# A change to a kernel

A Trainium2 kernel in raw Bass. Each change is traced through the code before it is run; then its result is given, and at the end why.

## The inputs

From the reference program:

~~~python
kernel_name = 'mk_vit_tower_postln_d1_tok_img1024_r4_1ee1a2'
~~~

The reference program's inputs, by name, type and shape:

~~~text
x: float32 [64, 3, 96, 96]
L0_tok_W: float32 [256, 768]
L0_tok_b: float32 [256]
L0_tok_cls_token: float32 [1, 1, 256]
L0_tok_pos_enc: float32 [1, 37, 256]
L0_attn_W_in: float32 [1024, 256]
L0_attn_conv_w: float32 [512, 1, 4]
L0_attn_conv_b: float32 [512]
L0_attn_W_x: float32 [33, 512]
L0_attn_W_dt: float32 [512, 1]
L0_attn_b_dt: float32 [512]
L0_attn_A_log: float32 [512, 16]
L0_attn_D_param: float32 [512]
L0_attn_W_out: float32 [256, 512]
L0_ffn_gate_w: float32 [32, 256]
L0_ffn_expert_gate: float32 [32, 128, 256]
L0_ffn_expert_up: float32 [32, 128, 256]
L0_ffn_expert_down: float32 [32, 256, 128]
L0_ffn_shared_gate_w: float32 [128, 256]
L0_ffn_shared_up_w: float32 [128, 256]
L0_ffn_shared_down_w: float32 [256, 128]
~~~

## The kernel

This version passes the check below. Parts that the changes do not touch are left out, as marked.

~~~python
from contextlib import ExitStack
import concourse.bass as bass
from concourse import mybir
F32 = mybir.dt.float32
BF16 = mybir.dt.bfloat16
ALU = mybir.AluOpType
ACT = mybir.ActivationFunctionType
AX = mybir.AxisListType
P = 128
IMAGES, CHANNELS, SIDE, PATCH = 64, 3, 96, 16
GRID = SIDE // PATCH
PATCHES = GRID * GRID
TOKENS = PATCHES + 1
FEATS = CHANNELS * PATCH * PATCH
DM, DI, STATES, TAPS = 256, 512, 16, 4
EXPERTS, TOPK, GROUPS, TOPG, HID = 32, 8, 8, 4, 128
PER_GROUP = EXPERTS // GROUPS
TI = 6
TILES = -(-IMAGES // TI)
N = TI * TOKENS
NB = N // 2
NP = TI * PATCHES
KF, KM, KI = FEATS // P, DM // P, DI // P
# ... lines 24 to 36 stand in the diff
        def ps(name):
            return ctx.enter_context(nc.psum_tensor(name, [P, 512], F32))
        def sem(name):
            return ctx.enter_context(nc.semaphore(name))
        tokw = sb("tokw", [P, KF, DM])
        inw = sb("inw", [P, KM, 2 * DI])
        outw = sb("outw", [P, KI, DM])
        gatew = sb("gatew", [P, KM, EXPERTS])
        sharedw = sb("sharedw", [P, WCOLS])
        xw_raw = sb("xw_raw", [P, KI, 1 + ROWS])
        xw = sb("xw", [P, KI, 3, ROWS])
        dtw = sb("dtw", [P, KI, P])
# ... lines 49 to 53 left out
        dt_scale = sb("dt_scale", [P, KI])
# ... lines 55 to 59 left out
        ident = sb("ident", [P, P])
        diag_d = sb("diag_d", [P, KI, P])
        averager = sb("averager", [P, P])
        sel = sb("sel", [SPLIT, ROWS, P], BF16)
        one_col = sb("one_col", [P, 1])
        eps_col = sb("eps_col", [P, 1])
# ... lines 66 to 68 left out
        h0 = sb("h0", [P, KM, N])
# ... lines 70 to 73 left out
        x2 = sb("x2", [P, KI, N])
        z2 = sb("z2", [P, KI, N])
        delta = sb("delta", [P, KI, N])
        soft = sb("soft", [P, KI, N])
        small = sb("small", [P, KI, N])
        series = sb("series", [P, KI, N])
        du = sb("du", [P, KI, N])
        bc_rows = sb("bc_rows", [SPLIT, N], BF16)
        w_rows = sb("w_rows", [SPLIT, N], BF16)
        rest = sb("rest", [SPLIT, N])
        mid = sb("mid", [SPLIT, N], BF16)
        decay = [sb(f"decay{q}", [P, KI * TI, TOKENS]) for q in range(2)]
        drive = [sb(f"drive{q}", [P, KI, N]) for q in range(2)]
        state = [sb(f"state{q}", [P, KI, N]) for q in range(2)]
        read = [sb(f"read{q}", [P, KI, N]) for q in range(2)]
        gated = sb("gated", [P, KI, N])
        r1 = sb("r1", [P, KM, N])
        r2 = sb("r2", [P, KM, N])
        centred = sb("centred", [P, KM, N])
        squared = sb("squared", [P, KM, N])
        rough = sb("rough", [P, N])
# ... lines 95 to 100 stand in the diff
        gsum = sb("gsum", [NB, 2, GROUPS + 8 - TOPG])
        gtop = sb("gtop", [NB, 2, 8])
        glist = sb("glist", [NB, 2, 8])
        gleft = sb("gleft", [NB, 2, GROUPS + 8 - TOPG])
        gmask = sb("gmask", [NB, 2, GROUPS])
        masked = sb("masked", [NB, 2, EXPERTS])
        etop = sb("etop", [NB, 2, 8])
        eleft = sb("eleft", [NB, 2, EXPERTS])
        wsel = sb("wsel", [NB, 2, EXPERTS])
# ... lines 110 to 116 stand in the diff
        hidw = [sb(f"hidw{q}", [P, 2, N]) for q in range(2)]
        tanh_s = sb("tanh_s", [P, N])
        act_s = sb("act_s", [P, N])
        hid_s = sb("hid_s", [P, N])
        Y = [ps("Y0"), ps("Y1")]
        GUt = ctx.enter_context(nc.psum_tensor("GU", [P, 2, 512], F32))
        GU = [GUt[:, 0, :], GUt[:, 1, :]]
        BC = [ps("BC0"), ps("BC1")]
        O = ps("O")
        W = ps("W")
        def two(bank):
            return bank[:, 0:2 * N].rearrange("p (c n) -> p c n", c=2)
# ... lines 129 to 143 left out
        z2_done = sem("z2_done")
        dt_done = sem("dt_done")
        rows_done = sem("rows_done")
        split_step = sem("split_step")
        soft_step = sem("soft_step")
# ... lines 149 to 151 left out
        delta_done = sem("delta_done")
        du_done = sem("du_done")
        y_init = sem("y_init")
        bc_done = sem("bc_done")
        decay_done = sem("decay_done")
        drive_done = sem("drive_done")
        decay_free = sem("decay_free")
        bc_free = sem("bc_free")
# ... lines 160 to 173 stand in the diff
        route_gate = sem("route_gate")
        w3_turned = sem("w3_turned")
        shared_gu = sem("shared_gu")
# ... lines 177 to 183 stand in the diff
        gu_free = sem("gu_free")
        wb_done = sem("wb_done")
        wb_free = sem("wb_free")
        hidw_free = sem("hidw_free")
        out_sent = sem("out_sent")
        LOADS = [(tokw, w_tok), (inw, w_in), (outw, w_out), (gatew, gate_w), (sharedw, shared), (xw_raw, w_x),
                 (posb, pos), (tokb, b_tok), (clsb, cls_tok), (convw, conv_w), (convb, conv_b),
                 (dt_scale, w_dt), (dt_bias, b_dt), (alog, a_log), (dpar, d_par)]
        CONSTS_POOL = 3
        CONV_OPS = KI * (TAPS - 1)
# ... lines 194 to 206 stand in the diff
            sp.sem_inc(out_sent, 16)
# ... lines 208 to 228 stand in the diff
            nc.gpsimd.memset(ident[:], 0.0).then_inc(consts_pool, 1)
            nc.gpsimd.memset(sel[:], 0.0).then_inc(consts_pool, 1)
            pool.wait_ge(consts_pool, 2)
            nc.gpsimd.affine_select(out=ident[:], in_=ident[:], compare_op=ALU.not_equal, fill=1.0, base=0,
                                    pattern=[[-1, P]], channel_multiplier=1).then_inc(consts_pool, 1)
            for part in range(3):
                nc.gpsimd.affine_select(out=sel[:], in_=sel[:], compare_op=ALU.not_equal, fill=1.0,
                                        base=-ROWS * part, pattern=[[-1, ROWS], [0, P]],
# ... lines 237 to 239 left out
            for q in range(2):
                nc.gpsimd.memset(decay[q][:], 0.0).then_inc(consts_pool, 1)
            nc.gpsimd.memset(glist[:], -2.0).then_inc(consts_pool, 1)
            nc.gpsimd.memset(gsum[:], -2.0).then_inc(consts_pool, 1)
        CONSTS_POOL = 11
        @block.tensor
# ... lines 246 to 261 stand in the diff
                    for k in range(KM):
                        mm = nc.tensor.matmul(bank[:, (c % 2) * N:(c % 2 + 1) * N], inw[:, k, c * P:(c + 1) * P],
# ... lines 264 to 383 stand in the diff
            nc.scalar.activation(aexp[:], alog[:], ACT.Exp).then_inc(aexp_done, 1)
            act.wait_ge(consts_dve, 1)
# ... lines 386 to 392 stand in the diff
                        src = Y[b][:, (c % 2) * N:(c % 2 + 1) * N]
                        nc.scalar.activation(xpad[:, c, :, TAPS - 1:PADT], src.rearrange("p (a t) -> p a t", a=TI),
# ... lines 395 to 423 stand in the diff
                    last = nc.scalar.activation(
                        decay[q][:, c * TI:(c + 1) * TI, 1:TOKENS],
# ... lines 426 to 460 stand in the diff
            dve.sem_inc(bc_free, 2)
            dve.sem_inc(gu_free, 1)
            dve.sem_inc(wb_free, 1)
            def setup():
# ... lines 465 to 486 left out
                nc.vector.tensor_scalar(rstd[:, 0:1], one_col[:], 1.0, None, ALU.mult).then_inc(setup_done, 1)
            setup()
            def split(no, bank, rows):
                base = SPLITS * no
                nc.vector.tensor_copy(rows[:], bank[0:SPLIT, 0:N]).then_inc(split_step, 1)
                dve.wait_ge(split_step, base + 1)
                nc.vector.tensor_tensor(rest[:], bank[0:SPLIT, 0:N], rows[:], ALU.subtract).then_inc(split_step, 1)
                dve.wait_ge(split_step, base + 2)
                nc.vector.tensor_copy(mid[:], rest[:]).then_inc(split_step, 1)
                dve.wait_ge(split_step, base + 3)
# ... lines 497 to 511 stand in the diff
                            dve.wait_ge(xpad_done, KI * i + c + 1)
                            dve.wait_ge(tap_done, KI * i + c + 1)
                        else:
                            dve.wait_ge(conv_done, CONV_OPS * i + KI * (k - 1) + c + 1)
# ... lines 516 to 529 stand in the diff
                nc.vector.tensor_tensor(small[:], small[:], series[:], ALU.mult).then_inc(softplus_step, 1)
                dve.wait_ge(soft_step, 3 * i + 3)
                nc.vector.tensor_scalar(soft[:], soft[:], ln_small[:], ln_small[:], ALU.max,
                                        ALU.subtract).then_inc(softplus_step, 1)
                dve.wait_ge(softplus_step, 3 * i + 2)
# ... lines 535 to 599 stand in the diff
                    done[0] += 1
                    ins.then_inc(route_step, 1)
                    dve.wait_ge(route_step, ROUTE * i + done[0])
                def gate():
                    dve.sem_inc(route_gate, 1)
# ... lines 605 to 630 left out
                for b in range(2):
                    last = nc.vector.tensor_scalar(w3[:, b], wsel[:, b:b + 1, :].broadcast_to([NB, 3, EXPERTS]),
# ... lines 633 to 663 stand in the diff
    from concourse import mybir as _mybir
# ... lines 665 to 671 left out
    x = x.reshape(TILES, TI, CHANNELS, GRID, PATCH, GRID, PATCH).transpose(0, 2, 4, 6, 1, 3, 5)
    x = x.reshape(TILES, KF, P, NP).transpose(0, 2, 1, 3)
    def expert(gate, up, down):
        e = gate.shape[0]
# ... lines 676 to 681 stand in the diff
        "b_tok": rows(a["L0_tok_b"]),
        "cls_tok": rows(a["L0_tok_cls_token"].reshape(DM)),
# ... lines 684 to 690 left out
        "a_log": rows(a["L0_attn_A_log"]).reshape(P, KI * STATES),
# ... lines 692 to 698 stand in the diff
    arrays, args = {}, []
# ... lines 700 to 708 left out
~~~

## The check

Each version is built for the chip and then run in the instruction-level simulator with its race detector on. The run must end, and the outputs must be finite and agree with the reference within bounds. A version can fail by a data race, a semaphore race, a deadlock, NaN or inf, wrong values, a read of memory that it has not written, or a refusal by the build. The simulator fills memory that was never written with NaN and refuses most reads of bytes that still belong to an earlier tile. The race detector takes semaphore waits and drains, with what follows from them, as order. Queue order serves between TensorE's matmuls and transposes, except in the row-tile case below; on another engine it does not order a compute instruction's write after an earlier compute instruction's read, whatever the distance. It also counts as data races, when nothing orders them, two engines on one PSUM bank and 32-partition quadrant, reads included; two matmuls from different row tiles of one tiling mode into one bank and quadrant; and two Pool instructions in which different Q7 cores both read or both write the same 16 partitions, the cores being counted from each operand's start partition. A wait on an engine's compute instruction covers its earlier compute instructions. Most reads of SBUF or PSUM bytes last written under another tensor's name are refused, padding included.

## Change 1, to the kernel above

~~~diff
--- before.py
+++ after.py
@@ -24,13 +24,16 @@
 PADT = TOKENS + TAPS - 1
 ROWS = 2 * STATES
 SPLIT = 3 * ROWS
-WCOLS = 4 * P + DM
-SLOTS = 4
-PAIRS = STATES // 2
+GCOLS = 4 * P
+WCOLS = GCOLS + DM
+PAIRS = EXPERTS // 2
+EARLY, LATE = 4, 4
+ROUNDS = 4
+SCANS, MIDDLE = STATES // ROUNDS, (PAIRS - EARLY - LATE) // ROUNDS
 EPS = 1e-5
 SMALL = 2.0 ** -11
 def build(nc, x, w_tok, b_tok, cls_tok, pos, w_in, conv_w, conv_b, w_x, w_dt, b_dt, a_log, d_par, w_out,
-          gate_w, experts, shared, out):
+          gate_w, experts_gu, experts_down, shared, out):
     with ExitStack() as ctx:
         def sb(name, shape, dt=F32):
             return ctx.enter_context(nc.sbuf_tensor(name, shape, dt))
@@ -95,6 +98,7 @@
         newton = sb("newton", [P, 2, N])
         rstd = sb("rstd", [P, N])
         h1 = sb("h1", [P, KM, N])
+        h1_next = sb("h1_next", [P, KM, N])
         outb = sb("outb", [P, KM, N])
         ex = sb("ex", [NB, 2, EXPERTS])
         score = sb("score", [NB, 2, EXPERTS])
@@ -110,7 +114,8 @@
         wsum = sb("wsum", [NB, 2])
         winv = sb("winv", [NB, 2])
         w3 = sb("w3", [NB, 2, 3, EXPERTS])
-        expw = [sb(f"expw{k}", [P, WCOLS]) for k in range(SLOTS)]
+        guw = [sb(f"guw{q}", [P, 2, GCOLS]) for q in range(2)]
+        downw = [sb(f"downw{q}", [P, 2, DM]) for q in range(2)]
         tanh_g = sb("tanh_g", [P, 2, N])
         act_g = sb("act_g", [P, 2, N])
         hid = sb("hid", [P, 2, N])
@@ -160,14 +165,10 @@
         read_free = sem("read_free")
         gated_done = sem("gated_done")
         outproj_done = sem("outproj_done")
-        r_done = sem("r_done")
-        mean_done = sem("mean_done")
-        centred_done = sem("centred_done")
-        squared_done = sem("squared_done")
-        var_done = sem("var_done")
-        rough_step = sem("rough_step")
-        newton_step = sem("newton_step")
-        norm_done = sem("norm_done")
+        def norm_sems(of):
+            return {n: sem(f"{of}_{n}") for n in ("sum", "mean", "centred", "squared", "var", "rough", "newton", "done")}
+        mix_norm = norm_sems("mix_norm")
+        out_norm = norm_sems("out_norm")
         logits_done = sem("logits_done")
         ex_done = sem("ex_done")
         route_step = sem("route_step")
@@ -177,7 +178,9 @@
         shared_tanh = sem("shared_tanh")
         shared_step = sem("shared_step")
         shared_down = sem("shared_down")
-        expert_in = [sem(f"expert_in{k}") for k in range(SLOTS)]
+        h1_copied = sem("h1_copied")
+        guw_in = [sem(f"guw_in{q}") for q in range(2)]
+        downw_in = [sem(f"downw_in{q}") for q in range(2)]
         gu_done = sem("gu_done")
         tanh_done = sem("tanh_done")
         act_done = sem("act_done")
@@ -194,13 +197,13 @@
         SPLITS = 4
         ROUTE = 19
         LNS = 2
-        def tiles(eng, tile):
-            tile(0, True, False)
-            with eng.Fori(1, TILES) as i:
-                tile(i, True, True)
-            tile(TILES, False, True)
-        def norm_no(i, which):
-            return 2 * i if which == 0 else 2 * i - 1
+        def periods(eng, period):
+            period(0, True, False, False)
+            period(1, True, True, False)
+            with eng.Fori(2, TILES) as i:
+                period(i, True, True, True)
+            period(TILES, False, True, True)
+            period(TILES + 1, False, False, True)
         block = ctx.enter_context(nc.Block())
         @block.sync
         def _(sp):
@@ -208,21 +211,28 @@
             for to, of in LOADS:
                 sp.dma_start(to[:], of).then_inc(weights_in, 16)
             sp.dma_start(patches[:], x[0]).then_inc(patches_in, 16)
-            def expert_pair(t, p):
-                for k in range(SLOTS):
-                    sp.wait_ge(hidw_free, 2 * (PAIRS * t + p) + k // 2 + 1)
-                    sp.dma_start(expw[k][:], experts[SLOTS * p + k]).then_inc(expert_in[k], 16)
-            def tile(t, more):
+            def pair(t, m, q):
+                sp.wait_ge(gu_done, PAIRS * t + m + 1)
+                sp.dma_start(guw[q][:], experts_gu[m]).then_inc(guw_in[q], 16)
+                sp.wait_ge(hidw_free, PAIRS * t + m + 1)
+                sp.dma_start(downw[q][:], experts_down[m]).then_inc(downw_in[q], 16)
+            def send(t):
+                sp.wait_ge(out_norm["done"], t + 1)
+                sp.dma_start(out[t], outb[:]).then_inc(out_sent, 16)
+            def tile(t, more, before):
                 if more:
                     sp.wait_ge(tok_done, t + 1)
                     sp.dma_start(patches[:], x[t + 1]).then_inc(patches_in, 16)
-                with sp.Fori(0, PAIRS) as p:
-                    expert_pair(t, p)
-                sp.wait_ge(norm_done, 2 * t + 2)
-                sp.dma_start(out[t], outb[:]).then_inc(out_sent, 16)
-            with sp.Fori(0, TILES - 1) as t:
-                tile(t, True)
-            tile(TILES - 1, False)
+                with sp.Fori(0, PAIRS // 2) as p:
+                    for q in range(2):
+                        pair(t, 2 * p + q, q)
+                if before:
+                    send(t - 1)
+            tile(0, True, False)
+            with sp.Fori(1, TILES - 1) as t:
+                tile(t, True, True)
+            tile(TILES - 1, False, True)
+            send(TILES - 1)
             sp.wait_ge(out_sent, 16 * (TILES + 1))
         @block.gpsimd
         def _(pool):
@@ -246,16 +256,18 @@
         def _(pe):
             pe.sem_inc(read_free, 2)
             pe.sem_inc(hidw_free, 2)
+            pe.sem_inc(gu_done, 2)
             pe.wait_ge(weights_in, 16 * len(LOADS))
             pe.wait_ge(consts_pool, CONSTS_POOL)
             pe.wait_ge(setup_done, 1)
-            def prologue(i):
+            def project_patches(i):
                 pe.wait_ge(patches_in, 16 * (i + 1))
                 for m in range(KM):
                     for k in range(KF):
-                        mm = nc.tensor.matmul(GU[0][:, m * NP:(m + 1) * NP], tokw[:, k, m * P:(m + 1) * P],
+                        mm = nc.tensor.matmul(BC[0][:, m * NP:(m + 1) * NP], tokw[:, k, m * P:(m + 1) * P],
                                               patches[:, k, :], start=(k == 0), stop=(k == KF - 1))
                 mm.then_inc(tok_done, 1)
+            def project_in(i):
                 pe.wait_ge(h0_done, i + 1)
                 for c in range(2 * KI):
                     bank = (Y + BC)[c // 2]
@@ -264,120 +276,157 @@
                                               h0[:, k, :], start=(k == 0), stop=(k == KM - 1))
                     if c % 2:
                         mm.then_inc(xz_done, 1)
+            def project_x(i):
                 pe.wait_ge(x2_done, i + 1)
+                pe.wait_ge(z2_done, 2 * i + 2)
                 for c in range(KI):
-                    mm = nc.tensor.matmul(GU[1][:, 0:N], dtw[:, c, :], x2[:, c, :], start=(c == 0), stop=(c == KI - 1))
+                    mm = nc.tensor.matmul(BC[0][:, 0:N], dtw[:, c, :], x2[:, c, :], start=(c == 0), stop=(c == KI - 1))
                 mm.then_inc(dt_done, 1)
                 for c in range(KI):
-                    mm = nc.tensor.matmul(W[0:SPLIT, 0:N], xw[:, c].rearrange("p a b -> p (a b)"), x2[:, c, :],
+                    mm = nc.tensor.matmul(BC[1][0:SPLIT, 0:N], xw[:, c].rearrange("p a b -> p (a b)"), x2[:, c, :],
                                           start=(c == 0), stop=(c == KI - 1))
                 mm.then_inc(rows_done, 1)
                 for c in range(KI):
                     mm = nc.tensor.matmul(Y[c // 2][:, (c % 2) * N:(c % 2 + 1) * N], diag_d[:, c, :], x2[:, c, :],
                                           start=(c % 2 == 0), stop=False, skip_group_check=True)
-                pe.wait_ge(split_step, SPLITS * 2 * i + SPLITS)
-                pe.wait_ge(z2_done, 2 * i + 2)
-            def shared_expert(i, mamba):
-                if mamba:
-                    pe.wait_ge(soft_step, 3 * i + 1)
+            def shared_gate_up(i):
+                pe.wait_ge(h1_copied, i)
                 for g in range(2):
                     for k in range(KM):
-                        mm = nc.tensor.matmul(GU[1][:, g * N:(g + 1) * N], sharedw[:, (2 * g + k) * P:(2 * g + k + 1) * P],
+                        mm = nc.tensor.matmul(GU[g][:, 0:N], sharedw[:, (2 * g + k) * P:(2 * g + k + 1) * P],
                                               h1[:, k, :], start=(k == 0), stop=(k == KM - 1))
                 mm.then_inc(shared_gu, 1)
+            def shared_out(i):
                 pe.wait_ge(shared_step, 2 * (i - 1) + 2)
                 for m in range(KM):
                     mm = nc.tensor.matmul(O[:, m * N:(m + 1) * N], sharedw[:, (4 + m) * P:(5 + m) * P], hid_s[:],
                                           start=(m == 0), stop=False, skip_group_check=True)
-                pe.wait_ge(split_step, SPLITS * 2 * i)
             def spread_bc(i, s, q):
                 pe.wait_ge(bc_free, STATES * i + s + 1)
                 for j in range(2):
                     mm = nc.tensor.matmul(BC[q][:, j * N:(j + 1) * N], sel[:, STATES * j + s, :], bc_rows[:],
                                           start=True, stop=True)
                 mm.then_inc(bc_done, 1)
-            def gate_up(i, p, s, q):
-                pe.wait_ge(gu_free, STATES * (i - 1) + s + 1)
+            def gate_up(i, m, q):
+                pe.wait_ge(gu_free, PAIRS * (i - 1) + m + 1)
+                pe.wait_ge(guw_in[q], 8 * (PAIRS * (i - 1) + m - q) + 16)
                 for j in range(2):
-                    pe.wait_ge(expert_in[2 * q + j], 16 * (PAIRS * (i - 1) + p + 1))
                     for g in range(2):
                         for k in range(KM):
                             mm = nc.tensor.matmul(GU[g][:, j * N:(j + 1) * N],
-                                                  expw[2 * q + j][:, (2 * g + k) * P:(2 * g + k + 1) * P],
+                                                  guw[q][:, j, (2 * g + k) * P:(2 * g + k + 1) * P],
                                                   h1[:, k, :], start=(k == 0), stop=(k == KM - 1))
                 mm.then_inc(gu_done, 1)
-                pe.wait_ge(wb_free, STATES * (i - 1) + s + 1)
+                pe.wait_ge(wb_free, PAIRS * (i - 1) + m + 1)
                 for j in range(2):
-                    mm = nc.tensor.matmul(W[:, j * N:(j + 1) * N], sel[:, 2 * s + j, :], w_rows[:], start=True, stop=True)
+                    mm = nc.tensor.matmul(W[:, j * N:(j + 1) * N], sel[:, 2 * m + j, :], w_rows[:], start=True, stop=True)
                 mm.then_inc(wb_done, 1)
+            def down(i, m, q):
+                pe.wait_ge(wb_free, PAIRS * (i - 1) + m + 2)
+                pe.wait_ge(downw_in[q], 8 * (PAIRS * (i - 1) + m - q) + 16)
+                for j in range(2):
+                    for c in range(KM):
+                        mm = nc.tensor.matmul(O[:, c * N:(c + 1) * N], downw[q][:, j, c * P:(c + 1) * P],
+                                              hidw[q][:, j, :], start=False, stop=False, skip_group_check=True)
+                mm.then_inc(hidw_free, 1)
             def sum_y(i, s, q):
                 pe.wait_ge(bc_free, STATES * i + s + 3)
                 for b in range(2):
                     mm = nc.tensor.matmul(Y[b][:, 0:2 * N], ident[:], read[q][:, 2 * b:2 * b + 2, :].rearrange("p c n -> p (c n)"),
                                           start=False, stop=False, skip_group_check=True)
                 mm.then_inc(read_free, 1)
-            def down(i, s, q):
-                pe.wait_ge(wb_free, STATES * (i - 1) + s + 2)
-                for j in range(2):
-                    for m in range(KM):
-                        mm = nc.tensor.matmul(O[:, m * N:(m + 1) * N], expw[2 * q + j][:, (4 + m) * P:(5 + m) * P],
-                                              hidw[q][:, j, :], start=False, stop=False, skip_group_check=True)
-                mm.then_inc(hidw_free, 1)
-            def norm(no, source):
-                pe.wait_ge(r_done, no + 1)
+            def mean(no, sems, source, bank):
+                pe.wait_ge(sems["sum"], no + 1)
                 for k in range(KM):
-                    mm = nc.tensor.matmul(GU[1][:, 0:N], averager[:], source[:, k, :], start=(k == 0), stop=(k == KM - 1))
-                mm.then_inc(mean_done, 1)
-                pe.wait_ge(squared_done, no + 1)
+                    mm = nc.tensor.matmul(bank[:, 0:N], averager[:], source[:, k, :], start=(k == 0), stop=(k == KM - 1))
+                mm.then_inc(sems["mean"], 1)
+            def variance(no, sems, bank):
+                pe.wait_ge(sems["squared"], no + 1)
                 for k in range(KM):
-                    mm = nc.tensor.matmul(W[:, 0:N], averager[:], squared[:, k, :], start=(k == 0), stop=(k == KM - 1))
-                mm.then_inc(var_done, 1)
-            def tile(i, mamba, moe):
-                if mamba:
-                    prologue(i)
-                if moe:
-                    shared_expert(i, mamba)
-                def first(p, s, q):
-                    if mamba:
-                        spread_bc(i, s, q)
-                    if moe:
-                        gate_up(i, p, s, q)
-                def second(s, q):
-                    if mamba:
-                        sum_y(i, s, q)
-                    if moe:
-                        down(i, s, q)
-                first(0, 0, 0)
-                with pe.Fori(0, PAIRS - 1) as p:
-                    first(p, 2 * p + 1, 1)
-                    second(2 * p, 0)
-                    first(p + 1, 2 * p + 2, 0)
-                    second(2 * p + 1, 1)
-                first(PAIRS - 1, STATES - 1, 1)
-                second(STATES - 2, 0)
-                second(STATES - 1, 1)
-                if moe:
-                    norm(norm_no(i, 1), r2)
-                if mamba:
-                    pe.wait_ge(gated_done, 2 * i + 2)
-                    for m in range(KM):
-                        for c in range(KI):
-                            mm = nc.tensor.matmul(GU[0][:, m * N:(m + 1) * N], outw[:, c, m * P:(m + 1) * P],
-                                                  gated[:, c, :], start=(c == 0), stop=(c == KI - 1))
-                    mm.then_inc(outproj_done, 1)
-                    norm(norm_no(i, 0), r1)
-                    pe.wait_ge(norm_done, norm_no(i, 0) + 1)
-                    for b in range(2):
-                        for k in range(KM):
-                            mm = nc.tensor.matmul(BC[1][0:NB, b * EXPERTS:(b + 1) * EXPERTS], h1[:, k, b * NB:(b + 1) * NB],
-                                                  gatew[:, k, :], start=(k == 0), stop=(k == KM - 1))
-                    mm.then_inc(logits_done, 1)
-                    pe.wait_ge(route_step, ROUTE * (i + 1))
-                    for b in range(2):
-                        mm = nc.tensor.transpose(BC[0][0:SPLIT, b * NB:(b + 1) * NB],
-                                                 w3[:, b].rearrange("p a e -> p (a e)"), ident[0:NB, 0:NB])
-                    mm.then_inc(w3_turned, 1)
-            tiles(pe, tile)
+                    mm = nc.tensor.matmul(bank[:, 0:N], averager[:], squared[:, k, :], start=(k == 0), stop=(k == KM - 1))
+                mm.then_inc(sems["var"], 1)
+            def project_out(i):
+                pe.wait_ge(gated_done, 2 * i + 2)
+                for m in range(KM):
+                    for c in range(KI):
+                        mm = nc.tensor.matmul(BC[0][:, m * N:(m + 1) * N], outw[:, c, m * P:(m + 1) * P],
+                                              gated[:, c, :], start=(c == 0), stop=(c == KI - 1))
+                mm.then_inc(outproj_done, 1)
+            def logits(i):
+                pe.wait_ge(mix_norm["done"], i + 1)
+                for b in range(2):
+                    for k in range(KM):
+                        mm = nc.tensor.matmul(Y[1][0:NB, b * EXPERTS:(b + 1) * EXPERTS], h1_next[:, k, b * NB:(b + 1) * NB],
+                                              gatew[:, k, :], start=(k == 0), stop=(k == KM - 1))
+                mm.then_inc(logits_done, 1)
+            def turn_weights(i):
+                pe.wait_ge(route_step, ROUTE * (i + 1))
+                for b in range(2):
+                    mm = nc.tensor.transpose(BC[0][0:SPLIT, b * NB:(b + 1) * NB],
+                                             w3[:, b].rearrange("p a e -> p (a e)"), ident[0:NB, 0:NB])
+                mm.then_inc(w3_turned, 1)
+            def period(i, mixer, experts, last):
+                def pair(m):
+                    if experts:
+                        gate_up(i, m, m % 2)
+                        if m:
+                            down(i, m - 1, (m - 1) % 2)
+                if experts:
+                    shared_gate_up(i)
+                    pe.wait_ge(split_step, SPLITS * 2 * i)
+                if last:
+                    mean(i - 2, out_norm, r2, Y[0])
+                if mixer:
+                    project_patches(i)
+                pair(0)
+                if experts:
+                    shared_out(i)
+                if last:
+                    variance(i - 2, out_norm, Y[1])
+                if mixer:
+                    if last:
+                        pe.wait_ge(out_norm["done"], i - 1)
+                    project_in(i)
+                pair(1)
+                pair(2)
+                if mixer:
+                    project_x(i)
+                pair(3)
+                if mixer:
+                    pe.wait_ge(split_step, SPLITS * 2 * i + SPLITS)
+                    pe.wait_ge(soft_step, 3 * i + 1)
+                    spread_bc(i, 0, 0)
+                    spread_bc(i, 1, 1)
+                def scan_round(p, final):
+                    for k in range(SCANS):
+                        s, m = SCANS * p + k, EARLY + MIDDLE * p + k // 2
+                        if experts and k % 2 == 0:
+                            gate_up(i, m, k // 2)
+                        if mixer:
+                            if not (final and k >= SCANS - 2):
+                                spread_bc(i, s + 2, k % 2)
+                            sum_y(i, s, k % 2)
+                        if experts and k % 2 == 0:
+                            down(i, m - 1, 1 - k // 2)
+                with pe.Fori(0, ROUNDS - 1) as p:
+                    scan_round(p, False)
+                scan_round(ROUNDS - 1, True)
+                pair(PAIRS - 4)
+                if mixer:
+                    project_out(i)
+                pair(PAIRS - 3)
+                if mixer:
+                    mean(i, mix_norm, r1, BC[1])
+                pair(PAIRS - 2)
+                if mixer:
+                    variance(i, mix_norm, Y[0])
+                    logits(i)
+                pair(PAIRS - 1)
+                if experts:
+                    down(i, PAIRS - 1, 1)
+                if mixer:
+                    turn_weights(i)
+            periods(pe, period)
         @block.scalar
         def _(act):
             act.wait_ge(weights_in, 16 * len(LOADS))
@@ -386,7 +435,7 @@
             nc.scalar.activation(ln_small[:], small_col[:], ACT.Ln, bias=one_col[:]).then_inc(aexp_done, 1)
             act.wait_ge(consts_pool, CONSTS_POOL)
             act.wait_ge(setup_done, 1)
-            def prologue(i):
+            def read_x(i):
                 for b in range(2):
                     act.wait_ge(xz_done, 4 * i + b + 1)
                     for c in range(2 * b, 2 * b + 2):
@@ -395,29 +444,27 @@
                                              ACT.Copy).then_inc(xpad_done, 1)
                         nc.scalar.activation(conv[:, c, :], src, ACT.Identity, scale=convw[:, c, TAPS - 1:TAPS],
                                              bias=convb[:, c:c + 1]).then_inc(tap_done, 1)
+            def tanh_z(i):
                 for b in range(2):
                     act.wait_ge(xz_done, 4 * i + 3 + b)
                     nc.scalar.activation(half_tanh_z[:, 2 * b:2 * b + 2, :], two(BC[b]), ACT.Tanh,
                                          scale=0.5).then_inc(z_tanh, 1)
+            def tanh_conv(i):
                 act.wait_ge(conv_done, CONV_OPS * (i + 1))
                 nc.scalar.activation(half_tanh[:], conv[:], ACT.Tanh, scale=0.5).then_inc(conv_tanh, 1)
+            def softplus(i):
                 act.wait_ge(dt_done, i + 1)
                 for c in range(KI):
-                    nc.scalar.activation(soft[:, c, :], GU[1][:, 0:N], ACT.Abs, scale=dt_scale[:, c:c + 1],
+                    nc.scalar.activation(soft[:, c, :], BC[0][:, 0:N], ACT.Abs, scale=dt_scale[:, c:c + 1],
                                          bias=dt_bias[:, c:c + 1])
-                    last = nc.scalar.activation(delta[:, c, :], GU[1][:, 0:N], ACT.Relu, scale=dt_scale[:, c:c + 1],
+                    last = nc.scalar.activation(delta[:, c, :], BC[0][:, 0:N], ACT.Relu, scale=dt_scale[:, c:c + 1],
                                                 bias=dt_bias[:, c:c + 1])
                 last.then_inc(soft_step, 1)
                 act.wait_ge(soft_step, 3 * i + 1)
                 nc.scalar.activation(soft[:], soft[:], ACT.Exp, scale=-1.0).then_inc(soft_step, 1)
-                act.wait_ge(soft_step, 3 * i + 2)
                 act.wait_ge(small_done, i + 1)
                 nc.scalar.activation(series[:], small[:], ACT.Identity, scale=-0.5, bias=one_col[:]).then_inc(series_done, 1)
                 nc.scalar.activation(soft[:], soft[:], ACT.Ln, bias=one_col[:]).then_inc(soft_step, 1)
-                act.wait_ge(delta_done, i + 1)
-            def shared_expert(i):
-                act.wait_ge(shared_gu, i)
-                nc.scalar.activation(tanh_s[:], GU[1][:, 0:N], ACT.Tanh, scale=0.5).then_inc(shared_tanh, 1)
             def decays(i, s, q):
                 act.wait_ge(decay_free, STATES * i + s + 1)
                 for c in range(KI):
@@ -426,35 +473,63 @@
                         delta[:, c, :].rearrange("p (a t) -> p a t", a=TI)[:, :, 1:TOKENS],
                         ACT.Exp, scale=aneg[:, s, c:c + 1])
                 last.then_inc(decay_done, 1)
-            def tanhs(i, s):
-                act.wait_ge(gu_done, STATES * (i - 1) + s + 1)
+            def tanhs(i, m):
+                act.wait_ge(gu_done, PAIRS * (i - 1) + m + 3)
                 nc.scalar.activation(tanh_g[:], two(GU[0]), ACT.Tanh, scale=0.5).then_inc(tanh_done, 1)
-            def norm(no):
-                act.wait_ge(centred_done, no + 1)
-                nc.scalar.activation(squared[:], centred[:], ACT.Square).then_inc(squared_done, 1)
-                act.wait_ge(var_done, no + 1)
-                nc.scalar.activation(rough[:], W[:, 0:N], ACT.Ln, bias=eps_col[:]).then_inc(rough_step, 1)
-                act.wait_ge(rough_step, 2 * no + 1)
-                nc.scalar.activation(rough[:], rough[:], ACT.Exp, scale=-0.5).then_inc(rough_step, 1)
-            def tile(i, mamba, moe):
-                if mamba:
-                    prologue(i)
-                if moe:
-                    shared_expert(i)
-                with act.Fori(0, PAIRS) as p:
-                    for q in range(2):
-                        if mamba:
-                            decays(i, 2 * p + q, q)
-                        if moe:
-                            tanhs(i, 2 * p + q)
-                if moe:
-                    norm(norm_no(i, 1))
-                if mamba:
-                    norm(norm_no(i, 0))
+            def square(no, sems):
+                act.wait_ge(sems["centred"], no + 1)
+                nc.scalar.activation(squared[:], centred[:], ACT.Square).then_inc(sems["squared"], 1)
+            def rough_rstd(no, sems, bank):
+                act.wait_ge(sems["var"], no + 1)
+                nc.scalar.activation(rough[:], bank[:, 0:N], ACT.Ln, bias=eps_col[:]).then_inc(sems["rough"], 1)
+                act.wait_ge(sems["rough"], 2 * no + 1)
+                nc.scalar.activation(rough[:], rough[:], ACT.Exp, scale=-0.5).then_inc(sems["rough"], 1)
+            def period(i, mixer, experts, last):
+                def pair(m):
+                    if experts:
+                        tanhs(i, m)
+                if experts:
+                    act.wait_ge(shared_gu, i)
+                    nc.scalar.activation(tanh_s[:], GU[0][:, 0:N], ACT.Tanh, scale=0.5).then_inc(shared_tanh, 1)
+                if last:
+                    square(i - 2, out_norm)
+                pair(0)
+                if last:
+                    rough_rstd(i - 2, out_norm, Y[1])
+                if mixer:
+                    read_x(i)
+                    tanh_z(i)
+                pair(1)
+                if mixer:
+                    tanh_conv(i)
+                pair(2)
+                if mixer:
+                    softplus(i)
+                pair(3)
+                if mixer:
+                    act.wait_ge(delta_done, i + 1)
+                with act.Fori(0, ROUNDS) as p:
+                    for k in range(SCANS):
+                        if mixer:
+                            decays(i, SCANS * p + k, k % 2)
+                        if experts and k % 2 == 0:
+                            tanhs(i, EARLY + MIDDLE * p + k // 2)
+                pair(PAIRS - 4)
+                pair(PAIRS - 3)
+                if mixer:
+                    square(i, mix_norm)
+                pair(PAIRS - 2)
+                if mixer:
+                    rough_rstd(i, mix_norm, Y[0])
                     act.wait_ge(logits_done, i + 1)
-                    nc.scalar.activation(ex[:], BC[1][0:NB, 0:2 * EXPERTS].rearrange("p (b e) -> p b e", b=2), ACT.Exp,
+                    nc.scalar.activation(ex[:], Y[1][0:NB, 0:2 * EXPERTS].rearrange("p (b e) -> p b e", b=2), ACT.Exp,
                                          scale=-1.0).then_inc(ex_done, 1)
-            tiles(act, tile)
+                pair(PAIRS - 1)
+                if mixer:
+                    if experts:
+                        act.wait_ge(out_norm["sum"], i)
+                    nc.scalar.activation(h1[:], h1_next[:], ACT.Copy).then_inc(h1_copied, 1)
+            periods(act, period)
         @block.vector
         def _(dve):
             dve.sem_inc(decay_free, 2)
@@ -497,15 +572,16 @@
                 nc.vector.tensor_copy(rows[ROWS:2 * ROWS, :], mid[ROWS:2 * ROWS, :])
                 nc.vector.tensor_tensor(rows[2 * ROWS:SPLIT, :], rest[2 * ROWS:SPLIT, :], mid[2 * ROWS:SPLIT, :],
                                         ALU.subtract).then_inc(split_step, 1)
-            def prologue(i):
+            def tokens(i):
                 dve.wait_ge(tok_done, i + 1)
                 for m in range(KM):
                     h0m = h0[:, m, :].rearrange("p (a t) -> p a t", a=TI)
                     nc.vector.tensor_tensor(
-                        h0m[:, :, 1:TOKENS], GU[0][:, m * NP:(m + 1) * NP].rearrange("p (a t) -> p a t", a=TI),
+                        h0m[:, :, 1:TOKENS], BC[0][:, m * NP:(m + 1) * NP].rearrange("p (a t) -> p a t", a=TI),
                         posb[:, m:m + 1, 1:TOKENS].broadcast_to([P, TI, PATCHES]), ALU.add)
                     last = nc.vector.tensor_copy(h0m[:, :, 0:1], posb[:, m:m + 1, 0:1].broadcast_to([P, TI, 1]))
                 last.then_inc(h0_done, 1)
+            def convolve(i):
                 for k in range(TAPS - 1):
                     for c in range(KI):
                         if k == 0:
@@ -516,14 +592,15 @@
                         convc = conv[:, c, :].rearrange("p (a t) -> p a t", a=TI)
                         nc.vector.scalar_tensor_tensor(convc, xpad[:, c, :, k:k + TOKENS], convw[:, c, k:k + 1],
                                                        convc, ALU.mult, ALU.add).then_inc(conv_done, 1)
+            def silu_z(i):
                 for b in range(2):
                     dve.wait_ge(z_tanh, 2 * i + b + 1)
                     nc.vector.scalar_tensor_tensor(z2[:, 2 * b:2 * b + 2, :], half_tanh_z[:, 2 * b:2 * b + 2, :], 1.0,
                                                    two(BC[b]), ALU.add, ALU.mult).then_inc(z2_done, 1)
+            def silu_conv(i):
                 dve.wait_ge(conv_tanh, i + 1)
                 nc.vector.scalar_tensor_tensor(x2[:], half_tanh[:], 1.0, conv[:], ALU.add, ALU.mult).then_inc(x2_done, 1)
-                dve.wait_ge(rows_done, i + 1)
-                split(2 * i, W, bc_rows)
+            def softplus(i):
                 dve.wait_ge(soft_step, 3 * i + 2)
                 nc.vector.tensor_scalar(small[:], soft[:], SMALL, None, ALU.min).then_inc(small_done, 1)
                 dve.wait_ge(series_done, i + 1)
@@ -535,65 +612,64 @@
                 nc.vector.tensor_tensor(soft[:], soft[:], small[:], ALU.add).then_inc(softplus_step, 1)
                 dve.wait_ge(softplus_step, 3 * i + 3)
                 nc.vector.tensor_tensor(delta[:], delta[:], soft[:], ALU.add).then_inc(delta_done, 1)
+            def delta_x(i):
                 dve.wait_ge(delta_done, i + 1)
                 nc.vector.scalar_tensor_tensor(du[:], x2[:], 0.5, delta[:], ALU.mult, ALU.mult).then_inc(du_done, 1)
                 dve.wait_ge(du_done, i + 1)
             def shared_expert(i):
                 dve.wait_ge(shared_tanh, i)
-                nc.vector.scalar_tensor_tensor(act_s[:], tanh_s[:], 1.0, GU[1][:, 0:N], ALU.add,
+                nc.vector.scalar_tensor_tensor(act_s[:], tanh_s[:], 1.0, GU[0][:, 0:N], ALU.add,
                                                ALU.mult).then_inc(shared_step, 1)
                 dve.wait_ge(shared_step, 2 * (i - 1) + 1)
-                nc.vector.scalar_tensor_tensor(hid_s[:], act_s[:], 0.5, GU[1][:, N:2 * N], ALU.mult,
+                nc.vector.scalar_tensor_tensor(hid_s[:], act_s[:], 0.5, GU[1][:, 0:N], ALU.mult,
                                                ALU.mult).then_inc(shared_step, 1)
-            def step(i, s, q, mamba, moe):
-                g = STATES * i + s
-                m = STATES * (i - 1) + s
-                if mamba:
-                    dve.wait_ge(bc_done, g + 1)
-                    nc.vector.tensor_tensor(drive[q][:], du[:], BC[q][:, None, 0:N].broadcast_to([P, KI, N]),
-                                            ALU.mult).then_inc(drive_done, 1)
-                if moe:
-                    dve.wait_ge(tanh_done, m + 1)
-                    nc.vector.scalar_tensor_tensor(act_g[:], tanh_g[:], 1.0, two(GU[0]), ALU.add,
-                                                   ALU.mult).then_inc(act_done, 1)
-                if mamba:
-                    dve.wait_ge(decay_done, g + 1)
-                    dve.wait_ge(drive_done, g + 1)
-                    nc.vector.tensor_tensor_scan(state[q][:].rearrange("p c n -> p (c n)"),
-                                                 decay[q][:].rearrange("p a t -> p (a t)"),
-                                                 drive[q][:].rearrange("p c n -> p (c n)"), 0.0,
-                                                 ALU.mult, ALU.add).then_inc(decay_free, 1)
-                if moe:
-                    dve.wait_ge(act_done, m + 1)
-                    nc.vector.tensor_tensor(hid[:], act_g[:], two(GU[1]), ALU.mult).then_inc(gu_free, 1)
-                if mamba:
-                    dve.wait_ge(decay_free, g + 3)
-                    dve.wait_ge(read_free, g + 1)
-                    nc.vector.tensor_tensor(read[q][:], state[q][:], BC[q][:, None, N:2 * N].broadcast_to([P, KI, N]),
-                                            ALU.mult).then_inc(bc_free, 1)
-                if moe:
-                    dve.wait_ge(gu_free, m + 2)
-                    dve.wait_ge(wb_done, m + 1)
-                    dve.wait_ge(hidw_free, m + 1)
-                    nc.vector.tensor_tensor(hidw[q][:], hid[:], two(W), ALU.mult).then_inc(wb_free, 1)
-            def norm(no, source, to):
-                dve.wait_ge(mean_done, no + 1)
-                nc.vector.tensor_tensor(centred[:], source[:], GU[1][:, None, 0:N].broadcast_to([P, KM, N]),
-                                        ALU.subtract).then_inc(centred_done, 1)
-                dve.wait_ge(rough_step, 2 * no + 2)
+            def drives(i, s, q):
+                dve.wait_ge(bc_done, STATES * i + s + 1)
+                nc.vector.tensor_tensor(drive[q][:], du[:], BC[q][:, None, 0:N].broadcast_to([P, KI, N]),
+                                        ALU.mult).then_inc(drive_done, 1)
+            def scan(i, s, q):
+                dve.wait_ge(decay_done, STATES * i + s + 1)
+                dve.wait_ge(drive_done, STATES * i + s + 1)
+                nc.vector.tensor_tensor_scan(state[q][:].rearrange("p c n -> p (c n)"),
+                                             decay[q][:].rearrange("p a t -> p (a t)"),
+                                             drive[q][:].rearrange("p c n -> p (c n)"), 0.0,
+                                             ALU.mult, ALU.add).then_inc(decay_free, 1)
+            def reads(i, s, q):
+                dve.wait_ge(decay_free, STATES * i + s + 3)
+                dve.wait_ge(read_free, STATES * i + s + 1)
+                nc.vector.tensor_tensor(read[q][:], state[q][:], BC[q][:, None, N:2 * N].broadcast_to([P, KI, N]),
+                                        ALU.mult).then_inc(bc_free, 1)
+            def act_gate(i, m):
+                dve.wait_ge(tanh_done, PAIRS * (i - 1) + m + 1)
+                nc.vector.scalar_tensor_tensor(act_g[:], tanh_g[:], 1.0, two(GU[0]), ALU.add,
+                                               ALU.mult).then_inc(act_done, 1)
+            def times_up(i, m):
+                dve.wait_ge(act_done, PAIRS * (i - 1) + m + 1)
+                nc.vector.tensor_tensor(hid[:], act_g[:], two(GU[1]), ALU.mult).then_inc(gu_free, 1)
+            def times_weight(i, m, q):
+                dve.wait_ge(gu_free, PAIRS * (i - 1) + m + 2)
+                dve.wait_ge(wb_done, PAIRS * (i - 1) + m + 1)
+                dve.wait_ge(hidw_free, PAIRS * (i - 1) + m + 1)
+                nc.vector.tensor_tensor(hidw[q][:], hid[:], two(W), ALU.mult).then_inc(wb_free, 1)
+            def centre(no, sems, source, bank):
+                dve.wait_ge(sems["mean"], no + 1)
+                nc.vector.tensor_tensor(centred[:], source[:], bank[:, None, 0:N].broadcast_to([P, KM, N]),
+                                        ALU.subtract).then_inc(sems["centred"], 1)
+            def normalise(no, sems, bank, to):
+                dve.wait_ge(sems["rough"], 2 * no + 2)
                 base = 4 * no
-                nc.vector.scalar_tensor_tensor(newton[:, 0, :], W[:, 0:N], EPS, rough[:], ALU.add,
-                                               ALU.mult).then_inc(newton_step, 1)
-                dve.wait_ge(newton_step, base + 1)
-                nc.vector.tensor_tensor(newton[:, 1, :], newton[:, 0, :], rough[:], ALU.mult).then_inc(newton_step, 1)
-                dve.wait_ge(newton_step, base + 2)
+                nc.vector.scalar_tensor_tensor(newton[:, 0, :], bank[:, 0:N], EPS, rough[:], ALU.add,
+                                               ALU.mult).then_inc(sems["newton"], 1)
+                dve.wait_ge(sems["newton"], base + 1)
+                nc.vector.tensor_tensor(newton[:, 1, :], newton[:, 0, :], rough[:], ALU.mult).then_inc(sems["newton"], 1)
+                dve.wait_ge(sems["newton"], base + 2)
                 nc.vector.tensor_scalar(newton[:, 0, :], newton[:, 1, :], -0.5, 1.5, ALU.mult,
-                                        ALU.add).then_inc(newton_step, 1)
-                dve.wait_ge(newton_step, base + 3)
-                nc.vector.tensor_tensor(rstd[:], newton[:, 0, :], rough[:], ALU.mult).then_inc(newton_step, 1)
-                dve.wait_ge(newton_step, base + 4)
+                                        ALU.add).then_inc(sems["newton"], 1)
+                dve.wait_ge(sems["newton"], base + 3)
+                nc.vector.tensor_tensor(rstd[:], newton[:, 0, :], rough[:], ALU.mult).then_inc(sems["newton"], 1)
+                dve.wait_ge(sems["newton"], base + 4)
                 nc.vector.tensor_tensor(to[:], centred[:], rstd[:, None, :].broadcast_to([P, KM, N]),
-                                        ALU.mult).then_inc(norm_done, 1)
+                                        ALU.mult).then_inc(sems["done"], 1)
             def router(i):
                 done = [0]
                 def in_turn(ins):
@@ -633,31 +709,79 @@
                                                    winv[:, b:b + 1], 0.5, ALU.mult, ALU.mult)
                 last.then_inc(route_step, 1)
                 assert done[0] + 1 == ROUTE, done
-            def tile(i, mamba, moe):
-                if mamba:
-                    prologue(i)
-                if moe:
+            def period(i, mixer, experts, last):
+                def pair(m):
+                    if experts:
+                        act_gate(i, m)
+                        times_up(i, m)
+                        times_weight(i, m, m % 2)
+                if experts:
                     shared_expert(i)
-                with dve.Fori(0, PAIRS) as p:
-                    for q in range(2):
-                        step(i, 2 * p + q, q, mamba, moe)
-                if moe:
-                    dve.wait_ge(hidw_free, STATES * i + 2)
-                    nc.vector.tensor_tensor(r2[:], two(O), h1[:], ALU.add).then_inc(r_done, 1)
-                    dve.wait_ge(out_sent, 16 * i)
-                    norm(norm_no(i, 1), r2, outb)
-                if mamba:
+                if last:
+                    centre(i - 2, out_norm, r2, Y[0])
+                if mixer:
+                    tokens(i)
+                pair(0)
+                if last:
+                    dve.wait_ge(out_sent, 16 * (i - 1))
+                    normalise(i - 2, out_norm, Y[1], outb)
+                if mixer:
+                    convolve(i)
+                    silu_z(i)
+                pair(1)
+                if mixer:
+                    silu_conv(i)
+                pair(2)
+                if mixer:
+                    dve.wait_ge(rows_done, i + 1)
+                    split(2 * i, BC[1], bc_rows)
+                    softplus(i)
+                pair(3)
+                if mixer:
+                    delta_x(i)
+                    drives(i, 0, 0)
+                def scan_round(p, final):
+                    for k in range(SCANS):
+                        s, m = SCANS * p + k, EARLY + MIDDLE * p + k // 2
+                        if mixer:
+                            scan(i, s, k % 2)
+                        if experts and k % 2 == 0:
+                            act_gate(i, m)
+                        if mixer and not (final and k == SCANS - 1):
+                            drives(i, s + 1, 1 - k % 2)
+                        if experts and k % 2 == 0:
+                            times_up(i, m)
+                        if mixer:
+                            reads(i, s, k % 2)
+                        if experts and k % 2 == 0:
+                            times_weight(i, m, k // 2)
+                with dve.Fori(0, ROUNDS - 1) as p:
+                    scan_round(p, False)
+                scan_round(ROUNDS - 1, True)
+                if mixer:
                     dve.wait_ge(read_free, STATES * i + STATES + 2)
                     for b in range(2):
                         nc.vector.scalar_tensor_tensor(gated[:, 2 * b:2 * b + 2, :], two(Y[b]), 0.5,
                                                        z2[:, 2 * b:2 * b + 2, :], ALU.mult, ALU.mult).then_inc(gated_done, 1)
+                pair(PAIRS - 4)
+                if mixer:
                     dve.wait_ge(outproj_done, i + 1)
-                    nc.vector.tensor_tensor(r1[:], two(GU[0]), h0[:], ALU.add).then_inc(r_done, 1)
-                    norm(norm_no(i, 0), r1, h1)
+                    nc.vector.tensor_tensor(r1[:], two(BC[0]), h0[:], ALU.add).then_inc(mix_norm["sum"], 1)
+                pair(PAIRS - 3)
+                if mixer:
+                    centre(i, mix_norm, r1, BC[1])
+                pair(PAIRS - 2)
+                if mixer:
+                    normalise(i, mix_norm, Y[0], h1_next)
                     router(i)
+                pair(PAIRS - 1)
+                if experts:
+                    dve.wait_ge(hidw_free, PAIRS * i + 2)
+                    nc.vector.tensor_tensor(r2[:], two(O), h1[:], ALU.add).then_inc(out_norm["sum"], 1)
+                if mixer:
                     dve.wait_ge(w3_turned, i + 1)
                     split(2 * i + 1, BC[0], w_rows)
-            tiles(dve, tile)
+            periods(dve, period)
 def kernel(**inputs):
     import numpy as _np
     import concourse.bacc as _bacc
@@ -676,6 +800,8 @@
         g, u = (w.transpose(0, 2, 1).reshape(e, KM, P, HID).transpose(0, 2, 1, 3).reshape(e, P, KM * HID)
                 for w in (gate, up))
         return _np.concatenate([g, u, down.transpose(0, 2, 1)], axis=2)
+    experts = expert(a["L0_ffn_expert_gate"], a["L0_ffn_expert_up"], a["L0_ffn_expert_down"])
+    experts = experts.reshape(PAIRS, 2, P, WCOLS).transpose(0, 2, 1, 3)
     given = {
         "x": x,
         "w_tok": rows(a["L0_tok_W"].T),
@@ -692,7 +818,8 @@
         "d_par": rows(a["L0_attn_D_param"]),
         "w_out": rows(a["L0_attn_W_out"].T),
         "gate_w": rows(a["L0_ffn_gate_w"].T),
-        "experts": expert(a["L0_ffn_expert_gate"], a["L0_ffn_expert_up"], a["L0_ffn_expert_down"]),
+        "experts_gu": experts[..., 0:GCOLS],
+        "experts_down": experts[..., GCOLS:WCOLS],
         "shared": expert(*(a[f"L0_ffn_shared_{n}_w"][None] for n in ("gate", "up", "down")))[0],
     }
     nc = _bacc.Bacc("TRN2", target_bir_lowering=False, num_devices=1)
~~~

### Trace

**Step 1. The hunks.**
- Constants: GCOLS=512, WCOLS=768, PAIRS=16 (was 8), EARLY=LATE=4, ROUNDS=4, SCANS=4, MIDDLE=(16-8)/4=2. `experts` is split into two arguments.
- SBUF: `h1_next` is added. `expw` (four slots) becomes `guw` (two) and `downw` (two).
- Semaphores: eight per norm, `h1_copied`, `guw_in`, `downw_in`. `gu_done` gets an initial 2.
- `tiles` becomes `periods`: 0, 1, Fori 2..10, 11, 12. The output norm moves one period later.
- SP: `pair` loads two halves, and `send` comes one tile late.
- PE: patches, dt and out-projection move to BC[0], rows to BC[1], norms to Y and BC[1], logits to Y[1]. The shared expert uses GU[0] and GU[1], and pairs are interleaved.
- ACT and DVE: the same regrouping, with `h1` copied from `h1_next` on ACT.
- Host: expert arrays are regrouped by pair.

**Step 2. Space and shapes.** `guw` takes 2·2·512·4 = 8192 B and `downw` takes 2·2·256·4 = 4096 B. Together they equal the old 4·768·4 = 12288 B. `h1_next` adds 1776 B, so growth is small. PSUM still has Y0, Y1, two GU, two BC, O and W: eight banks. The host reshape (16,2,P,768), transposed to (16,P,2,768), gives [P,2,512] and [P,2,256] per pair, which match the tiles.

**Step 3. Do the weight slots and their counters line up?** Let n = 16(i-1)+m. SP waits `gu_done` ≥ n+1. With the initial 2, that means pair n-2 has finished with `guw[q]`. `hidw_free` ≥ n+1 does the same for `downw[q]`. PE waits `8 * (PAIRS * (i - 1) + m - q) + 16`: n=0 and n=1 give 16, n=6 gives 64, and n=15 with q=1 gives 128, the eighth load of slot 1. Only one load per semaphore is in flight, because the next one waits for a pair that consumed the previous one. ACT's `PAIRS * (i - 1) + m + 3` subtracts the initial 2 correctly.

In the scan rounds, k=0 gives m=4+2p, q=0 and down m-1 in slot 1. k=2 gives m=5+2p, q=1 and down m-1 in slot 0. Parity holds, and the last round ends at m=11, with `pair(12)` following.

**Step 4. Can the weight loads deadlock?** `gate_up(n)` needs SP to have passed `hidw_free` for pair n-1, which is down(n-3). PE issues that down before `gate_up(n-1)`. No cycle appears.

**Step 5. Period 0, mixer only.** PE writes BC[0], and DVE `tokens` reads it and increments `h0_done`. `project_in` waits for that before overwriting BC[0]. `project_x` waits `z2_done` ≥ 2 before reusing BC[0] and BC[1], and `x2_done` covers Y through the convolution chain. `spread_bc` follows waits on `split_step` ≥ 4 (the reads of BC[1]) and `soft_step` ≥ 1 (the reads of BC[0]).

In the scan, `spread_bc(s+2)` waits `bc_free` ≥ s+3, meaning `reads(s)` is done. With initial 2, s=0 needs 3, which is one read. `drives(s+1)` overwrites `drive[1-q]` after `reads(s-1)` waited `decay_free` for scan s-1. The final round omits spreads 16 and 17 and drive 16. This holds.

**Step 6. Tail of period 0.** `project_out` waits `gated_done` ≥ 2, so Y is free for `variance` in Y[0] and `logits` in Y[1]. The mean goes to BC[1], whose last reader `reads(15)` is an earlier DVE instruction than the gated ones. `turn_weights` reuses BC[0] after the router, which lies behind the r1 read. ACT's copy to `h1` follows `logits_done`, which follows `mix_norm["done"]`, so `h1_next` is complete.

**Step 7. Period 1: is GU free when pair 0 begins?** On PE, `shared_gate_up(1)` waits `h1_copied` ≥ 1, then writes `GU[g][:, 0:N]` for both banks and increments `shared_gu`. Its readers are:
- ACT: `nc.scalar.activation(tanh_s[:], GU[0][:, 0:N], ...)` after `shared_gu` ≥ 1.
- DVE: `act_s` reads GU[0] after `shared_tanh` ≥ 1, then `hid_s` reads GU[1]. Each increments `shared_step`.

PE continues with `pe.wait_ge(split_step, SPLITS * 2 * i)`, which is ≥ 8. DVE reaches that value in `split(2 * 0 + 1, BC[0], w_rows)` at the end of period 0, before `shared_expert(1)`. Next, `project_patches(1)` waits only `patches_in` ≥ 32, a DMA released by `tok_done` ≥ 1. Then `pair(0)` runs `gate_up(1, 0, 0)`:
- `gu_free` ≥ 16·0+0+1 = 1, met by `dve.sem_inc(gu_free, 1)` at the start.
- `guw_in[0]` ≥ 16, met by the first load, which depends only on the initial `gu_done` of 2.

It then writes GU[0] and GU[1] with `start=True`. The wait on the readers, `pe.wait_ge(shared_step, 2 * (i - 1) + 2)`, stands in `shared_out`, called after `pair(0)`. Before the change it preceded the first `gate_up`.

**Step 8. Could another path order them?** `gu_free` is incremented only by `times_up`, never by the shared expert. The `wb_free` wait comes after the GU matmuls and would be met by its initial 1. In period 2, `gu_free` ≥ 17 is met once pair 15 of period 1 is done, again before `shared_expert(2)`. `mean(0, out_norm, ...)` waits for a sum made in period 1. SP's load for n=16 waits on `gu_done` and on earlier work in its queue, all from period 1 or before. No path leads from ACT's `tanh_s` read or DVE's two reads to the `gate_up` writes.

The Trainium skill's PSUM page says simultaneous TensorE-write and ScalarE or VectorE read on one bank and quadrant is a collision. The intervening patch matmuls give time but no order. These are the same columns 0:N, on all four quadrants.

**Step 9. Remaining places.** `shared_out` writes O with start=True; O's previous reader is r2, and `split_step` ≥ 8i, later on DVE, covers it. `mean` in Y[0] and `variance` in Y[1] follow the router's reads, and `project_in` waits `out_norm["done"]` ≥ i-1. ACT's copy into `h1` waits `out_norm["sum"]` ≥ i, which covers the reads by PE and DVE. These close.

**Step 10. Weighing.** The overwrite of GU in `gate_up(i, 0)` is unordered against the shared expert's reads from period 1 onward, and the detector sees this on any schedule. Wrong values are possible only if timing is unlucky. No deadlock was found. The expected first failure is a data race on GU.

Verdict before the run: it fails with a data race (chance of passing: 4 in 100).

### Result

The version failed with a data race.

~~~text
PsumBankConflict: PSUM bank conflict (core 0): PE WRITE(GU) and the earlier Activation READ(GU) both use PSUM bank 2, partitions 0-31, and nothing orders them: the earlier instruction is Activation instruction #94 and engine PE is only synchronized with Activation instructions through #93.
Prior Instruction I-2054 : ACT Activation wait:S[shared_gu]>=1 out=[dt.float32@tanh_s_set:[[222, 128], [1, 222]]] in=[dt.float32@GU_set:[[1024, 128], [1, 222]], 0, 0.5, 0] func=ActivationFunctionType.Tanh  update:S[shared_tanh]++1
Current Instruction I-466 :  PE Matmult wait:S[guw_in0]>=16 out=[dt.float32@GU_set:[[1024, 128], [1, 222]]] in=[dt.float32@h1_set:[[444, 128], [1, 222]], dt.float32@guw0_set:[[1024, 128], [1, 128]]] start_tensor_calc=True stop_tensor_calc=False tile_size=(128, 128) tile_position=(0, 0) 
~~~

## Trying a fix

Steps 7 and 8 found it: PE's matmul I-466 into `GU`, waiting only on `guw_in0`, is `gate_up(i, 0, 0)`; Activation #94, I-2054, is the `tanh_s` read. The `shared_step` wait must precede `pair(0)`; it covers DVE's two reads as well.

~~~diff
--- before.py
+++ after.py
@@ -298,5 +298,4 @@
                 mm.then_inc(shared_gu, 1)
             def shared_out(i):
-                pe.wait_ge(shared_step, 2 * (i - 1) + 2)
                 for m in range(KM):
                     mm = nc.tensor.matmul(O[:, m * N:(m + 1) * N], sharedw[:, (4 + m) * P:(5 + m) * P], hid_s[:],
@@ -379,4 +378,6 @@
                 if mixer:
                     project_patches(i)
+                if experts:
+                    pe.wait_ge(shared_step, 2 * (i - 1) + 2)
                 pair(0)
                 if experts:
~~~

The second `shared_step` increment follows DVE's reads of both banks, and `shared_tanh` puts ACT's read before them. `shared_out` stays behind the same wait in PE's queue. ACT and DVE handle the shared expert first in each period and need only `shared_gu`, already issued, so no cycle arises. Counts and space are unchanged. What remains is a second fault hidden behind this one; the other PSUM reuses and weight slots recount cleanly. Chance of passing: 88 in 100.

The patched version passed the check.

The run confirms that waiting for `shared_step` before `pair(0)` orders the three reads, and the check found no other fault behind it; the patched version was not run on a chip. It cures the fault; the patch matmuls stay ahead of the wait. `guw_in0` is the only wait that I-466 itself carries; `pe.wait_ge(gu_free, ...)` stands ahead of it in PE's queue and is met without the readers. A wait right after `shared_gate_up` would serve too.

## Why change 1 failed

A TensorE write into a PSUM bank and quadrant must be ordered after another engine's reads there, by semaphore waits or drains or what follows from them. That rule is the check's. The Trainium skill's PSUM page gives the chip's side: a TensorE write overlapping a read in one bank and quadrant raises `PSUM_COLLISION`, and the read can return wrong data. In the earlier kernel the wait stood in `shared_expert`, ahead of every `gate_up`. A chip is exposed; whether the accesses overlap in time is not run.

The trace in hindsight. Steps 7 and 8 decided it: step 7 finds the waits of `gate_up(1, 0, 0)` already met and the `shared_step` wait behind `pair(0)`, and step 8 rules out another path.

One statement in step 7 is too narrow: the first load for `guw_in[0]` does not depend only on the initial `gu_done` of 2. SP's `tile(0, True, False)` first waits for `tok_done` ≥ 1 and starts the next patch load. That wait lies in period 0 and orders none of the shared expert's reads, so the conclusion stands.

To carry over. When work is interleaved into a TensorE stream and a scratch PSUM bank changes users, check that a wait that follows the old user's last readers, directly or through other waits, comes before the new user's first matmul, or that the new user's own free-semaphore counts those readers.
